# A change to a kernel

A Trainium2 kernel in raw Bass. Each change is traced through the code before it is run; then its result is given, and at the end why.

## The kernel

This version passes the check below. Parts that the changes do not touch are left out, as marked.

~~~python
from contextlib import ExitStack
import concourse.bass as bass
from concourse import mybir
ALU = mybir.AluOpType
ACT = mybir.ActivationFunctionType
F32 = mybir.dt.float32
BF16 = mybir.dt.bfloat16
U16 = mybir.dt.uint16
AX_X = mybir.AxisListType.X
P = 128
TB = 512
DMA = 16
EPS = 1e-5
Q_PART = (0, 0, 1, 0, 2, 1)
K_PART = (0, 1, 0, 2, 0, 1)
ALIBI = 4
def project(nc, dram, T, C, H):
    NT = T // TB
    KC = C // P
    MQK = 2 * C // P
    SUB = TB // P
    D = C // H
    G = H // 4
    SCALE = float(D) ** -0.5
    assert NT % 2 == 0 and 2 * D == 32
    with ExitStack() as ctx:
        def sb(name, shape, dt):
            return ctx.enter_context(nc.sbuf_tensor(name, shape, dt))
        def sem(name):
            return ctx.enter_context(nc.semaphore(name))
        xT = sb("xT", [P, 2, KC, TB], F32)
        w_qkv = sb("w_qkv", [P, KC, 3 * C], F32)
        b_qk = sb("b_qk", [P, MQK], F32)
        b_qk_scaled = sb("b_qk_scaled", [P, MQK], F32)
        b_v = sb("b_v", [P, C], F32)
        full = sb("full", [P, 2, TB], F32)
        rest = sb("rest", [P, 2, TB], F32)
        parts = sb("parts", [P, 4, 3, TB], BF16)
        v_ones = sb("v_ones", [P, 2, SUB, G, 4, 2, D], F32)
        qk_psum = ctx.enter_context(nc.psum_tensor("qk_psum", [P, MQK, TB], F32))
        v_psum = ctx.enter_context(nc.psum_tensor("v_psum", [P, SUB // 2, 2, C], F32))
        w_loaded = sem("w_loaded")
        x_loaded = [sem("x_loaded_0"), sem("x_loaded_1")]
        bias_ready = sem("bias_ready")
        ones_ready = sem("ones_ready")
        qk_ready = sem("qk_ready")
        v_ready = sem("v_ready")
        full_ready = sem("full_ready")
        step_done = sem("step_done")
        parts_ready = sem("parts_ready")
        parts_stored = [sem(f"parts_stored_{i}") for i in range(4)]
        v_sb_ready = sem("v_sb_ready")
        v_stored = [sem("v_stored_0"), sem("v_stored_1")]
        waits_passed = sem("waits_passed")
        block = ctx.enter_context(nc.Block())
        @block.sync
        def _(sp):
# ... lines 58 to 68 stand in the diff
            pe.wait_ge(w_loaded, 3 * DMA)
            with pe.Fori(0, NT // 2) as i:
                for u in range(2):
                    pe.wait_ge(x_loaded[u], DMA * i + DMA)
                    for m in range(MQK):
                        pe.wait_ge(full_ready, 2 * MQK * i + MQK * u + m + 1)
                        for k in range(KC):
                            mm = nc.tensor.matmul(qk_psum[:, m, :], w_qkv[:, k, m * P:(m + 1) * P],
                                                  xT[:, u, k, :], start=k == 0, stop=k == KC - 1)
                        mm.then_inc(qk_ready, 1)
                    pe.wait_ge(v_sb_ready, 2 * i + u + 1)
                    for s in range(SUB):
                        for k in range(KC):
                            mm = nc.tensor.matmul(v_psum[:, s // 2, s % 2, :], xT[:, u, k, s * P:(s + 1) * P],
                                                  w_qkv[:, k, 2 * C:3 * C], start=k == 0, stop=k == KC - 1)
                    mm.then_inc(v_ready, 1)
        @block.scalar
        def _(act):
            act.sem_inc(full_ready, MQK)
            act.wait_ge(bias_ready, 1)
            with act.Fori(0, NT // 2) as i:
                for u in range(2):
                    for m in range(MQK):
                        n = MQK * u + m
# ... lines 93 to 99 stand in the diff
                                             bias=b_qk_scaled[:, m:m + 1], scale=scale).then_inc(full_ready, 1)
        @block.vector
        def _(dve):
            dve.sem_inc(parts_ready, 2)
            dve.sem_inc(v_sb_ready, 1)
            nc.vector.memset(v_ones[:], 1.0).then_inc(ones_ready, 1)
            dve.wait_ge(w_loaded, 3 * DMA)
            h = MQK // 2
            nc.vector.tensor_scalar_mul(b_qk_scaled[:, 0:h], b_qk[:, 0:h], SCALE)
            nc.vector.tensor_copy(b_qk_scaled[:, h:MQK], b_qk[:, h:MQK]).then_inc(bias_ready, 1)
            dve.wait_ge(ones_ready, 1)
            with dve.Fori(0, NT // 2) as i:
                for u in range(2):
                    for m in range(MQK):
                        n = MQK * u + m
                        dve.wait_ge(full_ready, 2 * MQK * i + n + 1 + MQK)
                        nc.vector.tensor_sub(rest[:, m % 2], full[:, m % 2], parts[:, m, 0]).then_inc(step_done, 1)
                        dve.wait_ge(step_done, 4 * MQK * i + 2 * n + 1)
                        nc.vector.tensor_copy(parts[:, m, 1], rest[:, m % 2]).then_inc(step_done, 1)
# ... lines 119 to 125 stand in the diff
                            v_psum[:, s // 2, s % 2, :].rearrange("p (h d) -> p h d", d=D),
                            b_v[:].rearrange("p (h d) -> p h d", d=D))
# ... lines 128 to 173 stand in the diff
    SUB = TB // P
    D = C // H
# ... lines 176 to 195 stand in the diff
        def ps(name, shape, dt):
            return ctx.enter_context(nc.psum_tensor(name, shape, dt))
# ... lines 198 to 204 stand in the diff
        ident = sb("ident", [P, P], BF16)
        chunk_max = sb("chunk_max", [P, NT, 16, 4], F32)
        row_max = sb("row_max", [P, NT, 16], F32)
        neg_parts = sb("neg_parts", [P, NT, 2, 16], BF16)
        neg_rows = sb("neg_rows", [32, NT, P], BF16)
        acc = sb("acc", [P, 2, TB], F32)
        recip = sb("recip", [P, 2, TB], F32)
        recip_y = sb("recip_y", [P, 2, TB], F32)
        y_out = sb("y_out", [P, 2, TB], F32)
        max_psum = ps("max_psum", [P, 2, 2 * TB], F32)
        score_psum = ps("score_psum", [P, SLOTS, TB], F32)
# ... lines 216 to 226 stand in the diff
        max_loaded = sem("max_loaded")
        scores_ready = sem("scores_ready")
        exp_done = sem("exp_done")
        pv_done = sem("pv_done")
        acc_copied = sem("acc_copied")
        norm_step = sem("norm_step")
        norm_ready = sem("norm_ready")
        y_ready = sem("y_ready")
        y_stored = [sem("y_stored_0"), sem("y_stored_1")]
        waits_passed = sem("waits_passed")
        block = ctx.enter_context(nc.Block())
        def load_q(sp, g, c):
            sp.dma_start(Qs[0:ALIBI, c], dram["alibi_q"].rearrange("(g j) r (n t) -> g n r j t", j=4, t=TB)[g, c]
                         ).then_inc(q_loaded[c], DMA)
# ... lines 241 to 391 stand in the diff
                    nc.vector.tensor_scalar_mul(neg_parts[:, tb, 0], row_max[:, tb], -1.0).then_inc(small_done, 1)
                    dve.wait_ge(small_done, small + 2)
# ... lines 394 to 441 stand in the diff
    KC = C // P
    KF = F // P
    G = H // 4
    D = C // H
    with ExitStack() as ctx:
        def sb(name, shape, dt):
            return ctx.enter_context(nc.sbuf_tensor(name, shape, dt))
        def ps(name, shape, dt):
            return ctx.enter_context(nc.psum_tensor(name, shape, dt))
        def sem(name):
            return ctx.enter_context(nc.semaphore(name))
        w_proj = sb("w_proj", [P, G, C], F32)
        b_proj = sb("b_proj", [P, C], F32)
        w1 = sb("w1", [P, KC, F], F32)
        w2 = sb("w2", [P, KC, F], F32)
        w3 = sb("w3", [P, KF, F], F32)
        w4 = sb("w4", [P, KF, F], F32)
        w5 = sb("w5", [P, KF, C], F32)
        scales = sb("scales", [P, 4, KF], F32)
        s5 = sb("s5", [P, C], F32)
        ident = sb("ident_f", [P, P], F32)
        minus_half = sb("minus_half", [P, SUB], F32)
        yT = sb("yT", [P, G, TB], F32)
        x = sb("x", [P, SUB, C], F32)
        z = sb("z", [P, SUB, C], F32)
        x1 = sb("x1", [P, SUB, C], F32)
        out_sb = sb("out_sb", [P, SUB, C], F32)
        x1T = sb("x1T", [P, KC, TB], F32)
        gate = sb("gate", [P, 2, TB], F32)
        hid = sb("hid", [P, 2, KF, TB], F32)
        stats = sb("stats", [P, SUB, 6], F32)
        moments = sb("moments", [P, SUB, 2], F32)
        var_eps = sb("var_eps", [P, SUB], F32)
        rstd = sb("rstd", [P, SUB], F32)
        row_psum = ps("row_psum", [P, 2, TB], F32)
        hid_psum = ps("hid_psum", [P, 4, TB], F32)
        w_loaded = sem("w_loaded_f")
        zeroed = sem("zeroed")
        y_loaded = sem("y_loaded")
        x_loaded = sem("x_loaded_f")
        proj_ready = sem("proj_ready")
        z_ready = sem("z_ready")
        stat_step = sem("stat_step")
        var_ready = sem("var_ready")
        rstd_ready = sem("rstd_ready")
        x1_ready = sem("x1_ready")
        turned = sem("turned")
        x1T_ready = sem("x1T_ready")
        hid_ready = sem("hid_ready")
        gate_ready = sem("gate_ready")
        up_ready = sem("up_ready")
        gelu_ready = sem("gelu_ready")
        down_ready = sem("down_ready")
        z2_ready = sem("z2_ready")
        sum_step = sem("sum_step")
        out_ready = sem("out_ready")
        out_stored = sem("out_stored")
        waits_passed = sem("waits_passed")
        block = ctx.enter_context(nc.Block())
        HT = 4 * KF
        W_DMAS = 4 + 1 + 5 + 2 + 1
        @block.sync
        def _(sp):
            sp.wait_ge(zeroed, 1)
            for j in range(4):
                sp.dma_start(w_proj[32 * j:32 * j + D], dram["w_proj"].rearrange("(g j d) n -> j d g n", j=4, d=D)[j]
                             ).then_inc(w_loaded, DMA)
            sp.dma_start(b_proj[:], dram["b_proj"]).then_inc(w_loaded, DMA)
            sp.dma_start(ident[:], dram["ident_f"]).then_inc(w_loaded, DMA)
            for w, name in ((w1, "w1T"), (w2, "w2T"), (w3, "h1T"), (w4, "h2T"), (w5, "w3T")):
                sp.dma_start(w[:], dram[name].rearrange("(k p) n -> p k n", p=P)).then_inc(w_loaded, DMA)
            sp.dma_start(scales[:], dram["scales"]).then_inc(w_loaded, DMA)
            sp.dma_start(s5[:], dram["s5"]).then_inc(w_loaded, DMA)
            with sp.Fori(0, NT) as i:
                sp.wait_ge(proj_ready, SUB * i)
                sp.dma_start(yT[:], dram["yT"].rearrange("g p (n t) -> n p g t", t=TB)[i]).then_inc(y_loaded, DMA)
                sp.wait_ge(z_ready, SUB * i)
                sp.dma_start(x[:], dram["x"].rearrange("(n s p) c -> n p s c", s=SUB, p=P)[i]).then_inc(x_loaded, DMA)
        @block.gpsimd
        def _(pool):
# ... lines 522 to 524 left out
            dst = dram["out"].rearrange("(n s p) c -> n p s c", s=SUB, p=P)
            with pool.Fori(0, NT) as i:
# ... lines 527 to 530 left out
                pool.sem_inc(waits_passed, 1)
# ... lines 532 to 534 left out
        def _(pe):
            pe.wait_ge(w_loaded, W_DMAS * DMA)
            with pe.Fori(0, NT) as i:
                pe.wait_ge(y_loaded, DMA * i + DMA)
                for s in range(SUB):
# ... lines 540 to 543 left out
                    for g in range(G):
                        mm = nc.tensor.matmul(row_psum[:, s % 2, 0:C], yT[:, g, s * P:(s + 1) * P], w_proj[:, g, :],
                                              start=g == 0, stop=g == G - 1)
                    mm.then_inc(proj_ready, 1)
                pe.wait_ge(z_ready, SUB * i + SUB)
                for s in range(SUB):
                    pe.wait_ge(x1_ready, SUB * i + s + 1)
                    for k in range(KC):
                        mm = nc.tensor.transpose(row_psum[:, k, s * P:(s + 1) * P], x1[:, s, k * P:(k + 1) * P], ident[:])
                mm.then_inc(turned, 1)
                pe.wait_ge(x1T_ready, KC * i + KC)
                for m in range(KF):
                    for t, w in enumerate((w1, w2)):
# ... lines 557 to 561 left out
                        for k in range(KC):
                            mm = nc.tensor.matmul(hid_psum[:, n % 4, :], w[:, k, m * P:(m + 1) * P], x1T[:, k, :],
                                                  start=k == 0, stop=k == KC - 1)
                        mm.then_inc(hid_ready, 1)
                for lay, w in enumerate((w3, w4)):
                    src = hid[:, lay]
                    for m in range(KF):
# ... lines 569 to 573 left out
                        for k in range(KF):
# ... lines 575 to 578 left out
                            mm = nc.tensor.matmul(hid_psum[:, n % 4, :], w[:, k, m * P:(m + 1) * P], src[:, k, :],
                                                  start=k == 0, stop=k == KF - 1)
                        mm.then_inc(hid_ready, 1)
                for s in range(SUB):
                    if s >= 2:
                        pe.wait_ge(z2_ready, SUB * i + s - 1)
                    for k in range(KF):
                        if s == 0:
                            pe.wait_ge(gelu_ready, 2 * KF * i + KF + k + 1)
                        mm = nc.tensor.matmul(row_psum[:, s % 2, 0:C], hid[:, 0, k, s * P:(s + 1) * P], w5[:, k, :],
                                              start=k == 0, stop=k == KF - 1)
                    mm.then_inc(down_ready, 1)
        @block.scalar
        def _(act):
            act.wait_ge(w_loaded, W_DMAS * DMA)
            with act.Fori(0, NT) as i:
                act.wait_ge(turned, i + 1)
                for k in range(KC):
                    nc.scalar.activation(x1T[:, k], row_psum[:, k], ACT.Copy).then_inc(x1T_ready, 1)
# ... lines 598 to 612 left out
        def _(dve):
            dve.wait_ge(w_loaded, W_DMAS * DMA)
            with dve.Fori(0, NT) as i:
                def layer_norm(src, dst, ready, half):
                    base = 2 * SUB * 2 * i + 2 * SUB * half
                    for s in range(SUB):
                        nc.vector.bn_stats(stats[:, s], src[:, s]).then_inc(stat_step, 1)
                    dve.wait_ge(stat_step, base + SUB)
                    dve.sem_inc(waits_passed, 1)
# ... lines 622 to 626 left out
                    for s in range(SUB):
                        nc.vector.tensor_scalar(dst[:, s], src[:, s], moments[:, s, 0:1], rstd[:, s:s + 1],
                                                ALU.subtract, ALU.mult).then_inc(ready, 1)
                dve.wait_ge(x_loaded, DMA * i + DMA)
# ... lines 631 to 640 left out
                for m in range(KF):
                    dve.wait_ge(gate_ready, KF * i + m + 1)
                    dve.wait_ge(hid_ready, HT * i + 2 * m + 2)
                    nc.vector.scalar_tensor_tensor(out=hid[:, 0, m], in0=hid_psum[:, (2 * m + 1) % 4],
                                                   scalar=scales[:, 1, m:m + 1], in1=gate[:, m % 2],
                                                   op0=ALU.mult, op1=ALU.mult).then_inc(up_ready, 1)
# ... lines 647 to 656 left out
def build(nc, dram, T, C, H, F):
    project(nc, dram, T, C, H)
    attention(nc, dram, T, C, H)
    ffn(nc, dram, T, C, H, F)
def kernel(**inputs):
# ... lines 662 to 666 left out
    T, C = x.shape
    H = 16
# ... lines 669 to 679 left out
    alibi_k = np.stack([pos % 128, pos - pos % 128, np.ones(T), np.ones(T)])
    alibi_q = np.stack([slope + 0 * pos, slope + 0 * pos, -slope * (pos % 128), -slope * (pos - pos % 128)], axis=1)
    future = np.where(np.arange(128)[None, :] > np.arange(128)[:, None], -1e30, 0.0)
    arrays = {
        "x": x,
        "xT": np.ascontiguousarray(x.T),
# ... lines 686 to 698 left out
        "ident": bf16_bits(np.eye(128)),
        "future": bf16_bits(future),
        "alibi_k": bf16_bits(alibi_k),
# ... lines 702 to 704 left out
    dram = {}
    for name, a in arrays.items():
        ap = nc.dram_tensor(name + "_dram", a.shape, _mybir.dt.from_np(a.dtype), kind="ExternalInput").ap()
        dram[name] = ap.bitcast(_mybir.dt.bfloat16) if a.dtype == np.uint16 else ap
    dram["parts"] = nc.dram_tensor("parts_dram", (3, 2 * C, T), _mybir.dt.bfloat16, kind="Internal").ap()
    dram["v_ones"] = nc.dram_tensor("v_ones_dram", (H // 4, 128, T // 128, 128), _mybir.dt.float32, kind="Internal").ap()
    dram["yT"] = nc.dram_tensor("yT_dram", (H // 4, 128, T), _mybir.dt.float32, kind="Internal").ap()
    dram["out"] = nc.dram_tensor("out_dram", (T, C), _mybir.dt.float32, kind="ExternalOutput").ap()
    build(nc, dram, T, C, H, F)
    r = run_bass_kernel_spmd(nc, [{k + "_dram": v for k, v in arrays.items()}], core_ids=[0])
    return r.results[0]["out_dram"].reshape(1, T, C)
~~~

## The check

Each version is built for the chip and then run in the instruction-level simulator with its race detector on. The run must end, and the outputs must be finite and agree with the reference within bounds. A version can fail by a data race, a semaphore race, a deadlock, NaN or inf, wrong values, a read of memory that it has not written, or a refusal by the build. The simulator fills memory that was never written with NaN and refuses most reads of bytes that still belong to an earlier tile.

## Change 1, to the kernel above

~~~diff
--- before.py
+++ after.py
@@ -58,11 +58,26 @@
             sp.dma_start(w_qkv[:], dram["w_attn"].rearrange("(k p) n -> p k n", p=P)).then_inc(w_loaded, DMA)
             sp.dma_start(b_qk[:], dram["b_qk"]).then_inc(w_loaded, DMA)
             sp.dma_start(b_v[:], dram["b_v"]).then_inc(w_loaded, DMA)
-            x_src = dram["xT"].rearrange("(k p) (n t) -> n p k t", p=P, t=TB)
+            for stored in (*parts_stored, *v_stored):
+                sp.sem_inc(stored, 1)
+            part_dst = dram["parts"].rearrange("c (m p) (n t) -> n m p c t", p=P, t=TB)
+            v_dst = dram["v_ones"].rearrange("g p (n s) e -> n g p s e", s=SUB)
             with sp.Fori(0, NT // 2) as i:
                 for u in range(2):
-                    sp.wait_ge(v_ready, 2 * i + u + 1)
-                    sp.dma_start(xT[:, u], x_src[2 * i + u]).then_inc(x_loaded[u], DMA)
+                    for m in range(MQK):
+                        sp.wait_ge(parts_ready, 2 * MQK * i + MQK * u + m + 3)
+                        sp.sem_inc(waits_passed, 1)
+                        sp.dma_start(part_dst[2 * i + u, m], parts[:, m]).then_inc(parts_stored[m], DMA)
+                    sp.wait_ge(v_sb_ready, 2 * i + u + 2)
+                    sp.sem_inc(waits_passed, 1)
+                    for g in range(G):
+                        sp.dma_start(v_dst[2 * i + u, g],
+                                     v_ones[:, u, :, g].rearrange("p s j c d -> p s (j c d)")
+                                     ).then_inc(v_stored[u], DMA)
+            for m in range(MQK):
+                sp.wait_ge(parts_stored[m], DMA * NT + 1)
+            for u in range(2):
+                sp.wait_ge(v_stored[u], DMA * G * NT // 2 + 1)
         @block.tensor
         def _(pe):
             pe.sem_inc(v_ready, 2)
@@ -93,7 +108,7 @@
                         scale = SCALE if m < MQK // 2 else 1.0
                         act.wait_ge(qk_ready, 2 * MQK * i + n + 1)
                         act.wait_ge(parts_ready, 2 * MQK * i + n + 1)
-                        act.wait_ge(parts_stored[m], 2 * DMA * i + DMA * u)
+                        act.wait_ge(parts_stored[m], 2 * DMA * i + DMA * u + 1)
                         nc.scalar.activation(full[:, m % 2], qk_psum[:, m, :], ACT.Identity,
                                              bias=b_qk_scaled[:, m:m + 1], scale=scale)
                         nc.scalar.activation(parts[:, m, 0], qk_psum[:, m, :], ACT.Identity,
@@ -119,7 +134,7 @@
                         dve.wait_ge(step_done, 4 * MQK * i + 2 * n + 2)
                         nc.vector.tensor_sub(parts[:, m, 2], rest[:, m % 2], parts[:, m, 1]).then_inc(parts_ready, 1)
                     dve.wait_ge(v_ready, 2 * i + u + 3)
-                    dve.wait_ge(v_stored[u], DMA * G * i)
+                    dve.wait_ge(v_stored[u], DMA * G * i + 1)
                     for s in range(SUB):
                         add = nc.vector.tensor_add(
                             v_ones[:, u, s, :, :, 0, :].rearrange("p g j d -> p (g j) d"),
@@ -128,46 +143,49 @@
                     add.then_inc(v_sb_ready, 1)
         @block.gpsimd
         def _(pool):
-            part_dst = dram["parts"].rearrange("c (m p) (n t) -> n m p c t", p=P, t=TB)
-            v_dst = dram["v_ones"].rearrange("g p (n s) e -> n g p s e", s=SUB)
+            x_src = dram["xT"].rearrange("(k p) (n t) -> n p k t", p=P, t=TB)
             with pool.Fori(0, NT // 2) as i:
                 for u in range(2):
-                    for m in range(MQK):
-                        pool.wait_ge(parts_ready, 2 * MQK * i + MQK * u + m + 3)
-                        pool.sem_inc(waits_passed, 1)
-                        pool.dma_start(part_dst[2 * i + u, m], parts[:, m]).then_inc(parts_stored[m], DMA)
-                    pool.wait_ge(v_sb_ready, 2 * i + u + 2)
+                    pool.wait_ge(v_ready, 2 * i + u + 1)
                     pool.sem_inc(waits_passed, 1)
-                    for g in range(G):
-                        pool.dma_start(v_dst[2 * i + u, g],
-                                       v_ones[:, u, :, g].rearrange("p s j c d -> p s (j c d)")
-                                       ).then_inc(v_stored[u], DMA)
-            for m in range(MQK):
-                pool.wait_ge(parts_stored[m], DMA * NT)
-            for u in range(2):
-                pool.wait_ge(v_stored[u], DMA * G * NT // 2)
+                    pool.dma_start(xT[:, u], x_src[2 * i + u]).then_inc(x_loaded[u], DMA)
 def plan(NT, SUB):
     LEAD = 3
-    steps = [(tb, sb) for tb in range(NT) for sb in range(SUB * (tb + 1))]
-    first_step = [SUB * SUB * 0 + sum(SUB * (b + 1) for b in range(tb)) for tb in range(NT + 1)]
-    chunks = [-(-(tb + 1) // 2) for tb in range(NT)]
-    units = [(tb, u, j, c) for tb in range(NT) for c in range(chunks[tb]) for u in range(SUB) for j in range(4)]
-    last_unit = [sum(16 * chunks[b] for b in range(tb + 1)) for tb in range(NT)]
-    width = [min(8, SUB * tb + u + 1 - 8 * c) for tb, u, _, c in units]
-    total = [0]
-    for w in width:
-        total.append(total[-1] + w)
-    units_before = []
-    for n in range(len(steps) + 1):
-        tb = max([b for b in range(NT) if first_step[b] - LEAD <= n], default=0)
-        if tb == NT - 1:
-            units_before.append(len(units))
-            continue
-        a, b = first_step[tb] - LEAD, first_step[tb + 1] - LEAD
-        done, due = total[last_unit[tb]], total[last_unit[tb + 1]]
-        goal = done + (due - done) * (n - a) / (b - a)
-        units_before.append(next(k for k in range(len(total)) if total[k] >= goal - 1e-9))
-    return steps, first_step, chunks, units, last_unit, units_before
+    PE_COLUMN, DVE_COLUMN, DVE_FIXED = 1 / 2.4, 1 / 0.96, 60.0
+    steps = [(p, tb, s) for p in range(2) for tb in range(NT) for s in range(SUB * (tb + 1))]
+    first_step = [n for n, (_, _, s) in enumerate(steps) if s == 0] + [len(steps)]
+    chunks = [-(-SUB * (tb + 1) // 8) for tb in range(NT)]
+    ring, unit_left = [], []
+    late = []
+    for p in range(2):
+        for tb in range(NT):
+            for c in range(chunks[tb]):
+                for u in range(SUB):
+                    for j in range(4):
+                        if len(late) and late[0][0] == len(ring):
+                            ring.append(("turn", late.pop(0)[1]))
+                        last = (c, u, j) == (chunks[tb] - 1, SUB - 1, 3)
+                        ring.append(("unit", (p, tb, u, j, c, last)))
+            late.append((len(ring) + 2, NT * p + tb))
+    ring.append(("turn", late.pop(0)[1]))
+    ring_before, r, pe, dve = [], 0, 0.0, 0.0
+    for n in range(len(steps)):
+        start = r
+        while r < len(ring):
+            kind, what = ring[r]
+            k = what if kind == "turn" else NT * what[0] + what[1]
+            if first_step[k] > n + LEAD and dve > pe + 1000:
+                break
+            if kind == "unit":
+                w = min(8, SUB * what[1] + what[2] + 1 - 8 * what[4]) * P
+                pe = max(pe, dve - 2000) + w * PE_COLUMN
+                dve = max(dve, pe) + w * DVE_COLUMN + DVE_FIXED
+            r += 1
+        ring_before.append((start, r))
+        _, tb, s = steps[n]
+        pe += 8 * PE_COLUMN * (TB - P * max(0, s - SUB * tb))
+    assert r == len(ring)
+    return steps, first_step, chunks, ring, ring_before
 def attention(nc, dram, T, C, H):
     NT = T // TB
     NB = T // P
@@ -176,20 +194,12 @@
     G = H // 4
     QK_ROWS = ALIBI + len(Q_PART) * D
     ROWS = QK_ROWS + 2
-    steps, first_step, chunks, units, last_unit, units_before = plan(NT, SUB)
-    NSTEP, NTILE, NUNIT = len(steps), 4 * len(steps), len(units) + NT
+    steps, first_step, chunks, ring, ring_before = plan(NT, SUB)
+    NSTEP, NTILE, NRING, NTB = len(steps), 4 * len(steps), len(ring), 2 * NT
     SLOTS = 3
     PSLOTS = 12
-    assert NTILE % SLOTS == 0 and NTILE % PSLOTS == 0 and NUNIT % 2 == 0 and ROWS <= P
-    ring = []
-    for k, unit in enumerate(units):
-        for tb in range(NT):
-            if k == last_unit[tb] + 2:
-                ring.append(("turn", tb))
-        ring.append(("unit", k))
-    ring.append(("turn", NT - 1))
-    place = {what: r for r, what in enumerate(ring)}
-    ring_before = [place[("unit", k)] if k < len(units) else len(ring) for k in units_before]
+    LAG = 2
+    assert NTILE % SLOTS == 0 and NTILE % PSLOTS == 0 and NRING % 2 == 0 and ROWS <= P
     with ExitStack() as ctx:
         def sb(name, shape, dt):
             return ctx.enter_context(nc.sbuf_tensor(name, shape, dt))
@@ -198,7 +208,7 @@
         def sem(name):
             return ctx.enter_context(nc.semaphore(name))
         Qs = sb("Qs", [P, NT, 4, TB], BF16)
-        Ks = sb("Ks", [P, NT, 4, TB], BF16)
+        Ks = sb("Ks", [P, 2, NT, 4, TB], BF16)
         Vs = sb("Vs", [P, NB, 4, 2 * D], F32)
         probs = sb("probs", [P, PSLOTS, TB], F32)
         future = sb("future", [P, P], BF16)
@@ -216,11 +226,10 @@
         y_psum = ps("y_psum", [P, TB], F32)
         const_loaded = sem("const_loaded")
         q_loaded = [sem(f"q_loaded_{c}") for c in range(NT)]
-        k_loaded = [sem(f"k_loaded_{c}") for c in range(NT)]
+        k_loaded = [[sem(f"k_loaded_{p}_{c}") for c in range(NT)] for p in range(2)]
         v_loaded = [sem(f"v_loaded_{c}") for c in range(NT)]
         ring_ready = sem("ring_ready")
         ring_free = sem("ring_free")
-        chunks_done = sem("chunks_done")
         small_done = sem("small_done")
         neg_ready = sem("neg_ready")
         neg_rows_ready = sem("neg_rows_ready")
@@ -241,151 +250,174 @@
             for n, part in enumerate(Q_PART):
                 src = dram["parts"][part].rearrange("(a g j d) (n t) -> a g n d j t", a=2, j=4, d=D, t=TB)
                 sp.dma_start(Qs[ALIBI + n * D:ALIBI + (n + 1) * D, c], src[0, g, c]).then_inc(q_loaded[c], DMA)
-        def load_k(sp, g, c):
+        def load_k(sp, g, p, c):
             for n, part in enumerate(K_PART):
                 src = dram["parts"][part].rearrange("(a g j d) (n t) -> a g n d j t", a=2, j=4, d=D, t=TB)
-                sp.dma_start(Ks[ALIBI + n * D:ALIBI + (n + 1) * D, c], src[1, g, c]).then_inc(k_loaded[c], DMA)
+                sp.dma_start(Ks[ALIBI + n * D:ALIBI + (n + 1) * D, p, c], src[1, g, c]).then_inc(k_loaded[p][c], DMA)
         def load_v(sp, g, c):
             sp.dma_start(Vs[:, SUB * c:SUB * (c + 1)].rearrange("p s j e -> p s (j e)"),
                          dram["v_ones"][g, :, SUB * c:SUB * (c + 1), :]).then_inc(v_loaded[c], DMA)
         Q_DMAS, K_DMAS = 1 + len(Q_PART), len(K_PART)
+        CONST_DMAS = 2 + 4 * 2 * 2
         @block.sync
         def _(sp):
             sp.dma_start(ident[:], dram["ident"]).then_inc(const_loaded, DMA)
             sp.dma_start(future[:], dram["future"]).then_inc(const_loaded, DMA)
-            for j in range(4):
-                sp.dma_start(Ks[0:ALIBI, :, j], dram["alibi_k"].rearrange("r (n t) -> r n t", t=TB)
-                             ).then_inc(const_loaded, DMA)
-                sp.dma_start(Ks[QK_ROWS:ROWS, :, j], dram["alibi_k"][2:4].rearrange("r (n t) -> r n t", t=TB)
-                             ).then_inc(const_loaded, DMA)
+            for p in range(2):
+                for j in range(4):
+                    sp.dma_start(Ks[0:ALIBI, p, :, j], dram["alibi_k"].rearrange("r (n t) -> r n t", t=TB)
+                                 ).then_inc(const_loaded, DMA)
+                    sp.dma_start(Ks[QK_ROWS:ROWS, p, :, j], dram["alibi_k"][2:4].rearrange("r (n t) -> r n t", t=TB)
+                                 ).then_inc(const_loaded, DMA)
             for c in range(NT):
                 load_q(sp, 0, c)
-                load_k(sp, 0, c)
+                load_k(sp, 0, 0, c)
                 load_v(sp, 0, c)
-            with sp.Fori(0, G - 1) as g:
+            for c in range(NT):
+                load_k(sp, 1, 1, c)
+            def next_q(i, p, g):
                 for c in range(NT):
-                    sp.wait_ge(scores_ready, NTILE * g + 4 * first_step[c + 1])
-                    load_q(sp, g + 1, c)
+                    sp.wait_ge(scores_ready, NTILE * i + 4 * first_step[NT * p + c + 1])
+                    load_q(sp, g, c)
+            def next_v(i, p, g):
                 for c in range(NT):
-                    n = first_step[NT - 1] + SUB * (c + 1)
-                    sp.wait_ge(scores_ready, NTILE * g + 4 * n)
-                    load_k(sp, g + 1, c)
-                    sp.wait_ge(pv_done, NSTEP * g + n + 3)
-                    load_v(sp, g + 1, c)
+                    n = first_step[NT * p + NT - 1] + SUB * (c + 1)
+                    sp.wait_ge(pv_done, NSTEP * i + n + PSLOTS // 4)
+                    load_v(sp, g, c)
+            with sp.Fori(0, G // 2 - 1) as i:
+                next_q(i, 0, 2 * i + 1)
+                next_v(i, 0, 2 * i + 1)
+                for c in range(NT):
+                    load_k(sp, 2 * i + 2, 0, c)
+                next_q(i, 1, 2 * i + 2)
+                next_v(i, 1, 2 * i + 2)
+                for c in range(NT):
+                    load_k(sp, 2 * i + 3, 1, c)
+            next_q(G // 2 - 1, 0, G - 1)
+            next_v(G // 2 - 1, 0, G - 1)
         @block.tensor
         def _(pe):
-            pe.sem_inc(pv_done, 3)
-            pe.wait_ge(const_loaded, 10 * DMA)
-            def max_unit(g, r):
-                kind, k = ring[r]
-                pe.wait_ge(ring_free, NUNIT * g + r + 1)
+            pe.sem_inc(pv_done, PSLOTS // 4)
+            pe.wait_ge(const_loaded, CONST_DMAS * DMA)
+            def ring_entry(i, r):
+                kind, what = ring[r]
+                pe.wait_ge(ring_free, NRING * i + r + 1)
                 if kind == "turn":
-                    pe.wait_ge(neg_ready, NT * g + k + 1)
+                    pe.wait_ge(neg_ready, NTB * i + what + 1)
                     nc.tensor.transpose(max_psum[0:32, r % 2, 0:P // 2].bitcast(BF16),
-                                        neg_parts[:, k].rearrange("p c n -> p (c n)"), ident[:]).then_inc(ring_ready, 1)
+                                        neg_parts[:, what % NT].rearrange("p c n -> p (c n)"), ident[:]
+                                        ).then_inc(ring_ready, 1)
                     return
-                tb, u, j, c = units[k]
-                if k == 0 or units[k - 1][0] != tb:
-                    pe.wait_ge(q_loaded[tb], Q_DMAS * DMA * g + Q_DMAS * DMA)
-                    pe.wait_ge(k_loaded[tb], K_DMAS * DMA * g + K_DMAS * DMA)
+                p, tb, u, j, c, _ = what
+                if (u, j, c) == (0, 0, 0):
+                    pe.wait_ge(q_loaded[tb], Q_DMAS * DMA * (2 * i + p + 1))
+                    pe.wait_ge(k_loaded[p][tb], K_DMAS * DMA * (i + 1))
                 q_block = Qs[0:QK_ROWS, tb, j, u * P:(u + 1) * P]
                 end = (SUB * tb + u + 1) * P
                 for s in range(8 * P * c, min(8 * P * (c + 1), end), TB):
                     w = min(TB, end - s)
                     diag = s + w == end
                     out = max_psum[:, r % 2, s - 8 * P * c:s - 8 * P * c + w]
-                    mm = nc.tensor.matmul(out, q_block, Ks[0:QK_ROWS, s // TB, j, 0:w], start=True, stop=not diag)
+                    mm = nc.tensor.matmul(out, q_block, Ks[0:QK_ROWS, p, s // TB, j, 0:w], start=True, stop=not diag)
                     if diag:
                         mm = nc.tensor.matmul(out[:, w - P:w], ident[:], future[:], start=False, stop=True)
                 mm.then_inc(ring_ready, 1)
-            def score_tile(g, n, j):
-                tb, s = steps[n]
+            def score_tile(i, n, j):
+                p, tb, s = steps[n]
                 skip = max(0, s - SUB * tb) * P
                 e = 4 * n + j
                 out = score_psum[:, e % SLOTS, 0:TB - skip]
                 diag = s >= SUB * tb
-                pe.wait_ge(exp_done, NTILE * g + e + 1)
-                mm = nc.tensor.matmul(out, Ks[0:ROWS, s // SUB, j, (s % SUB) * P:(s % SUB + 1) * P],
+                pe.wait_ge(exp_done, NTILE * i + e + 1)
+                mm = nc.tensor.matmul(out, Ks[0:ROWS, p, s // SUB, j, (s % SUB) * P:(s % SUB + 1) * P],
                                       Qs[0:ROWS, tb, j, skip:TB], start=True, stop=not diag)
                 if diag:
                     mm = nc.tensor.matmul(out[:, 0:P], future[:], ident[:], start=False, stop=True)
                 mm.then_inc(scores_ready, 1)
-            def weigh(g, n):
-                tb, s = steps[n]
+            def weigh(i, n):
+                p, tb, s = steps[n]
                 skip = max(0, s - SUB * tb) * P
                 if s == 0:
-                    pe.wait_ge(acc_copied, NT * g + tb + 1)
+                    pe.wait_ge(acc_copied, NTB * i + NT * p + tb + 1)
                 if s == SUB * tb:
-                    pe.wait_ge(v_loaded[tb], DMA * g + DMA)
-                pe.wait_ge(exp_done, NTILE * g + 4 * n + 4 + SLOTS)
+                    pe.wait_ge(v_loaded[tb], DMA * (2 * i + p + 1))
+                pe.wait_ge(exp_done, NTILE * i + 4 * n + 4 + SLOTS)
                 for j in range(4):
                     mm = nc.tensor.matmul(y_psum[32 * j:32 * j + 32, skip:TB], Vs[:, s, j, :],
                                           probs[:, (4 * n + j) % PSLOTS, 0:TB - skip],
                                           start=s == 0, stop=s == SUB * (tb + 1) - 1)
                 mm.then_inc(pv_done, 1)
-            with pe.Fori(0, G) as g:
-                for r in range(ring_before[0]):
-                    max_unit(g, r)
+            with pe.Fori(0, G // 2) as i:
                 for n in range(NSTEP):
-                    tb, s = steps[n]
-                    a, b = ring_before[n], ring_before[n + 1]
-                    mid = (a + b + 1) // 2
+                    p, tb, s = steps[n]
+                    a, b = ring_before[n]
+                    mid = (a + b + 1) // 2 if n else b
+                    for r in range(a, mid):
+                        ring_entry(i, r)
                     if s == 0:
-                        pe.wait_ge(max_loaded, 2 * DMA * NT * g + 2 * DMA * (tb + 1))
-                    score_tile(g, n, 0)
-                    score_tile(g, n, 1)
-                    for r in range(a, mid):
-                        max_unit(g, r)
-                    if n:
-                        weigh(g, n - 1)
-                    score_tile(g, n, 2)
+                        pe.wait_ge(max_loaded, 2 * DMA * (NTB * i + NT * p + tb + 1))
+                    score_tile(i, n, 0)
+                    score_tile(i, n, 1)
+                    if n >= LAG:
+                        weigh(i, n - LAG)
+                    score_tile(i, n, 2)
                     for r in range(mid, b):
-                        max_unit(g, r)
-                    score_tile(g, n, 3)
-                weigh(g, NSTEP - 1)
+                        ring_entry(i, r)
+                    score_tile(i, n, 3)
+                for n in range(NSTEP - LAG, NSTEP):
+                    weigh(i, n)
         @block.scalar
         def _(act):
             act.sem_inc(exp_done, SLOTS)
             act.sem_inc(acc_copied, 1)
-            def take_sums(g, tb):
-                act.wait_ge(pv_done, NSTEP * g + first_step[tb + 1] + 3)
-                if tb >= 2:
-                    act.wait_ge(y_ready, NT * g + tb - 1)
-                else:
-                    act.wait_ge(y_ready, NT * g)
-                nc.scalar.activation(acc[:, tb % 2], y_psum[:], ACT.Copy).then_inc(acc_copied, 1)
-            with act.Fori(0, G) as g:
+            for b in range(2):
+                act.sem_inc(y_stored[b], 1)
+            y_dst = dram["yT"].rearrange("g p (n t) -> g n p t", t=TB)
+            def store_y(i, k):
+                act.wait_ge(y_ready, NTB * i + k + 3)
+                act.dma_start(y_dst[2 * i + k // NT, k % NT], y_out[:, k % 2]).then_inc(y_stored[k % 2], DMA)
+            def take_sums(i, k):
+                act.wait_ge(pv_done, NSTEP * i + first_step[k + 1] + PSLOTS // 4)
+                act.wait_ge(y_ready, NTB * i + k + 1)
+                nc.scalar.activation(acc[:, k % 2], y_psum[:], ACT.Copy).then_inc(acc_copied, 1)
+                if k >= 2:
+                    store_y(i, k - 2)
+            with act.Fori(0, G // 2) as i:
                 for n in range(NSTEP):
-                    tb, s = steps[n]
+                    p, tb, s = steps[n]
                     skip = max(0, s - SUB * tb) * P
-                    act.wait_ge(pv_done, NSTEP * g + n + 1)
+                    act.wait_ge(pv_done, NSTEP * i + n + 1)
                     for j in range(4):
                         e = 4 * n + j
-                        act.wait_ge(scores_ready, NTILE * g + e + 1)
+                        act.wait_ge(scores_ready, NTILE * i + e + 1)
                         nc.scalar.activation(probs[:, e % PSLOTS, 0:TB - skip], score_psum[:, e % SLOTS, 0:TB - skip],
                                              ACT.Exp).then_inc(exp_done, 1)
-                    if s == 0 and tb > 0:
-                        take_sums(g, tb - 1)
-                take_sums(g, NT - 1)
+                    if s == LAG - 1 and n >= LAG:
+                        take_sums(i, NT * p + tb - 1)
+                take_sums(i, NTB - 1)
+                store_y(i, NTB - 2)
+                store_y(i, NTB - 1)
+            for b in range(2):
+                act.wait_ge(y_stored[b], DMA * NT * (G // 2) + 1)
         @block.vector
         def _(dve):
             dve.sem_inc(ring_free, 2)
-            def reduce_unit(g, r):
-                kind, k = ring[r]
-                dve.wait_ge(ring_ready, NUNIT * g + r + 1)
+            def reduce_entry(i, r):
+                kind, what = ring[r]
+                dve.wait_ge(ring_ready, NRING * i + r + 1)
                 if kind == "turn":
-                    nc.vector.tensor_copy(neg_rows[:, k], max_psum[0:32, r % 2, 0:P // 2].bitcast(BF16)
+                    nc.vector.tensor_copy(neg_rows[:, what % NT], max_psum[0:32, r % 2, 0:P // 2].bitcast(BF16)
                                           ).then_inc(neg_rows_ready, 1)
-                    dve.wait_ge(neg_rows_ready, NT * g + k + 1)
+                    dve.wait_ge(neg_rows_ready, NTB * i + what + 1)
                     dve.sem_inc(ring_free, 1)
                     return
-                tb, u, j, c = units[k]
+                p, tb, u, j, c, last = what
                 w = min(8 * P, (SUB * tb + u + 1 - 8 * c) * P)
                 nc.vector.reduce_max(chunk_max[:, tb, 4 * j + u, c:c + 1], max_psum[:, r % 2, 0:w], AX_X
                                      ).then_inc(ring_free, 1)
-                if k + 1 == last_unit[tb]:
-                    small = 2 * (NT * g + tb)
-                    dve.wait_ge(ring_free, NUNIT * g + r + 3)
+                if last:
+                    small = 2 * (NTB * i + NT * p + tb)
+                    dve.wait_ge(ring_free, NRING * i + r + 3)
                     nc.vector.reduce_max(row_max[:, tb], chunk_max[:, tb, :, 0:chunks[tb]], AX_X
                                          ).then_inc(small_done, 1)
                     dve.wait_ge(small_done, small + 1)
@@ -394,48 +426,41 @@
                     nc.vector.scalar_tensor_tensor(out=neg_parts[:, tb, 1], in0=row_max[:, tb], scalar=-1.0,
                                                    in1=neg_parts[:, tb, 0], op0=ALU.mult, op1=ALU.subtract
                                                    ).then_inc(neg_ready, 1)
-            def norm(g, tb):
-                dve.wait_ge(acc_copied, NT * g + tb + 2)
-                nc.vector.reciprocal(recip[:, tb % 2], acc[:, tb % 2]).then_inc(norm_step, 1)
-                dve.wait_ge(norm_step, NT * g + tb + 1)
+            def norm(i, k):
+                dve.wait_ge(acc_copied, NTB * i + k + 2)
+                nc.vector.reciprocal(recip[:, k % 2], acc[:, k % 2]).then_inc(norm_step, 1)
+                dve.wait_ge(norm_step, NTB * i + k + 1)
                 dve.sem_inc(waits_passed, 1)
-                nc.vector.stream_shuffle(recip_y[:, tb % 2], recip[:, tb % 2],
-                                         [D + i % D for i in range(32)]).then_inc(norm_ready, 1)
-            with dve.Fori(0, G) as g:
-                for r in range(ring_before[0]):
-                    reduce_unit(g, r)
+                nc.vector.stream_shuffle(recip_y[:, k % 2], recip[:, k % 2],
+                                         [D + r % D for r in range(32)]).then_inc(norm_ready, 1)
+            with dve.Fori(0, G // 2) as i:
                 for n in range(NSTEP):
-                    tb, s = steps[n]
-                    for r in range(ring_before[n], ring_before[n + 1]):
-                        reduce_unit(g, r)
-                    if s == 1 and tb > 0:
-                        norm(g, tb - 1)
-                norm(g, NT - 1)
+                    p, tb, s = steps[n]
+                    for r in range(*ring_before[n]):
+                        reduce_entry(i, r)
+                    if s == LAG and n >= 4:
+                        norm(i, NT * p + tb - 1)
+                norm(i, NTB - 1)
         @block.gpsimd
         def _(pool):
-            y_dst = dram["yT"].rearrange("g p (n t) -> g n p t", t=TB)
-            def send_max(g, tb):
-                pool.wait_ge(neg_rows_ready, NT * g + tb + 1)
+            pool.sem_inc(y_ready, 2)
+            def send_max(i, k):
+                pool.wait_ge(neg_rows_ready, NTB * i + k + 1)
                 pool.sem_inc(waits_passed, 1)
                 for part in range(2):
-                    pool.dma_start(Qs[QK_ROWS + part:QK_ROWS + part + 1, tb].rearrange("p j t -> p (j t)"),
-                                   neg_rows[16 * part:16 * part + 16, tb]).then_inc(max_loaded, DMA)
-            def scale_y(g, tb):
-                pool.wait_ge(norm_ready, NT * g + tb + 1)
-                pool.wait_ge(y_stored[tb % 2], DMA * (NT // 2) * g + DMA * (tb // 2))
-                nc.gpsimd.tensor_tensor(y_out[:, tb % 2], acc[:, tb % 2], recip_y[:, tb % 2], ALU.mult
+                    pool.dma_start(Qs[QK_ROWS + part:QK_ROWS + part + 1, k % NT].rearrange("p j t -> p (j t)"),
+                                   neg_rows[16 * part:16 * part + 16, k % NT]).then_inc(max_loaded, DMA)
+            def scale_y(i, k):
+                pool.wait_ge(norm_ready, NTB * i + k + 1)
+                pool.wait_ge(y_stored[k % 2], DMA * (NT * i + k // 2) + 1)
+                nc.gpsimd.tensor_tensor(y_out[:, k % 2], acc[:, k % 2], recip_y[:, k % 2], ALU.mult
                                         ).then_inc(y_ready, 1)
-                pool.wait_ge(y_ready, NT * g + tb + 1)
-                pool.sem_inc(waits_passed, 1)
-                pool.dma_start(y_dst[g, tb], y_out[:, tb % 2]).then_inc(y_stored[tb % 2], DMA)
-            with pool.Fori(0, G) as g:
-                send_max(g, 0)
-                for tb in range(1, NT):
-                    send_max(g, tb)
-                    scale_y(g, tb - 1)
-                scale_y(g, NT - 1)
-            for b in range(2):
-                pool.wait_ge(y_stored[b], DMA * G * NT // 2)
+            with pool.Fori(0, G // 2) as i:
+                send_max(i, 0)
+                for k in range(1, NTB):
+                    send_max(i, k)
+                    scale_y(i, k - 1)
+                scale_y(i, NTB - 1)
 def ffn(nc, dram, T, C, H, F):
     NT = T // TB
     SUB = TB // P
~~~

### Trace

1. The hunks, in order.
 - `project`, sync: SP now stores `parts` and `v_ones`. It adds `sp.sem_inc(stored, 1)` on `parts_stored[0..3]` and `v_stored[0..1]`, and the final waits get `+ 1`.
 - `project`, scalar and vector: the waits on `parts_stored[m]` and `v_stored[u]` get `+ 1`.
 - `project`, gpsimd: Pool now loads `xT`, waiting on `v_ready`.
 - `plan`: steps run over two passes `p`. `ring` holds units and turns, and `ring_before` becomes (start, end) pairs from a small timing model.
 - `attention` setup: `Ks` gains a dimension of 2, `k_loaded` becomes `[p][c]`, `chunks_done` goes, and `LAG = 2` appears.
 - sync: `CONST_DMAS = 18`, with new orders `next_q`, `next_v`, `load_k`.
 - tensor: `ring_entry`, `score_tile` and `weigh` use the new counts; ring entries before `mid` move ahead of the `max_loaded` wait.
 - scalar: ACT now stores y (`store_y`), and `y_stored` gets a start of 1.
 - vector: `reduce_entry` and `norm` use the new counts.
 - gpsimd: `y_ready` starts at 2, and `scale_y` no longer stores.

2. `project`, loads. Pool does `pool.wait_ge(v_ready, 2 * i + u + 1)` and PE starts with `pe.sem_inc(v_ready, 2)`. At i=0, thresholds 1 and 2 are met by the start value. At i=1, u=0 the threshold is 3, met by the last V matmul of block 0, which is the final reader of `xT[:, 0]`. TensorE matmuls complete in program order, so the overwrite is ordered.

3. `project`, stores. For m=0 at i=0, SP waits `parts_ready >= 3`: start 2 plus the first `tensor_sub` into `parts[:, 0, 2]`. ACT rewrites `parts[:, 0]` at u=1 after `parts_stored[0] >= 17`, which is start 1 plus one full 16. Could the extra 1 let a wait pass at 15 of 16? It is included in every threshold, so the full 16 is still needed. For `v_stored`, at i=1 the threshold is 16·G+1, all G stores. The ends, `DMA * NT + 1` and `DMA * G * NT // 2 + 1`, match NT stores per m and G·NT/2 per u. These close.

4. Constants and sizes. H = 16 gives G = 4. Constant DMAs are 2 + 2·4·2 = 18, and `CONST_DMAS = 2 + 4 * 2 * 2` is 18. `NT % 2 == 0` in `project` means NT is at least 2. `Ks` grows by NT·4·512·2 bytes per partition, 8 KiB at NT=2. T is not printed, so no exact total is formed.

5. `plan`, step indices. With SUB=4, pass 0 gives steps (0,0,0..3), then (0,1,0..7). So `first_step[0] = 0` and `first_step[1] = 4` for every allowed NT.

6. `plan`, ring indices. tb=0 has `chunks[0] = 1`, so 1·4·4 = 16 units fill indices 0 to 15. Then `late.append((len(ring) + 2, NT * p + tb))` records (18, 0). With tb=1 the ring appends units at 16 and 17, and at length 18 it inserts `("turn", 0)`. So turn 0 sits at index 18, behind two units with k = 1.

7. Question: does the range for n=0 reach index 18? Each unit adds w/2.4 to `pe` after `max(pe, dve - 2000)`, and w/0.96 + 60 to `dve`.
 - u=0, w=128, four units: pe = 213, dve = 53 + 4·193.3 = 827.
 - u=1, w=256: pe = 640, dve = 827 + 4·326.7 = 2133.
 - u=2, w=384: dve = 2593, 3053, 3513, 3973. pe = 800, 960, 1053+160 = 1213, 1513+160 = 1673.
 - u=3, w=512: pe = 1973+213 = 2187 with dve = 4567; then 2780 and 5160; then 3373 and 5753; then 3967 and 6347.

 At r=16, k = 0·NT + 1 = 1. The test is `first_step[k] > n + LEAD and dve > pe + 1000`. The first half is 4 > 3, true. The second is 6347 > 4967, true. The loop breaks and `ring_before[0] = (0, 16)`. Turn 0 is outside.

8. PE trip for n=0. `mid = (a + b + 1) // 2 if n else b` gives mid = 16, so PE issues entries 0 to 15. Then s == 0 and PE runs `pe.wait_ge(max_loaded, 2 * DMA * (NTB * i + NT * p + tb + 1))`, which is 32 at i=0. The next entries, 16 and later, come only in the body of n=1, behind this wait in PE's program.

9. Who can raise `max_loaded`? Only `send_max`, with two DMAs of 16. `send_max(0, 0)` first does `pool.wait_ge(neg_rows_ready, NTB * i + k + 1)`, that is 1. The only increment is the DVE `tensor_copy` in the turn branch of `reduce_entry`, behind `dve.wait_ge(ring_ready, NRING * i + r + 1)` with r=18, that is 19. After entries 0 to 15 `ring_ready` is 16, and its only source is PE. `neg_rows_ready` and `max_loaded` get no start value in the changed blocks or at their printed declarations. PE waits for Pool, Pool for DVE, DVE for PE.

10. Could something stop the run before that wait? Entries 0 and 1 need `ring_free` 1 and 2, given by `dve.sem_inc(ring_free, 2)`; later ones follow each reduction. Entry 15 carries `last`, and its DVE wait is `NRING * i + r + 3` = 18 = 2 + 16, its own reduction included, so that passes. `q_loaded[0]` needs 7·16 and `k_loaded[0][0]` 6·16, both issued unconditionally before SP's loop. These pass.

11. The old plan as a comparison: at n=0 it had tb=0, a=-3, b=1, so its goal lay three quarters of the way through tb=1's work. The turn was then inside the first range. The new cutoff is exactly at the tb=1 boundary, so the two-unit delay of the turn becomes fatal.

12. Remaining places. K reloads: `next_v(i, 0, ...)` has waited `pv_done` for all of pass 0 before `load_k(sp, 2 * i + 2, 0, c)`, so old K is free; pass 1 is alike. Last `load_k` for p=1 at i = G//2-2 loads group G-1 = 3, as needed. V reload waits for the `weigh` of its last reader.

13. y path. `take_sums` at k waits `y_ready >= k+1` with start 2: k=2 needs 3, after `scale_y(0)` has read `acc[:, 0]`. `store_y(i, k)` waits k+3, start 2 plus k+1 products, all on Pool in order of k. `scale_y` at k=2 waits `y_stored[0] >= 17`, one full store plus the start. ACT issues `store_y(0)` after `take_sums(2)`, which needs no `scale_y(2)`. No cycle there.

14. Weighing. `project` closes, and `attention` stops at its first `max_loaded` wait for every allowed NT. The cycle comes from constants in `plan`, not from timing on the chip, so it is certain on every schedule. No output of attention is reached, so the forecast is a deadlock.

Verdict before the run: it deadlocks (chance of passing: 3 in 100).

### Result

The version deadlocked.

~~~text
DeadlockException: Deadlock detected!
simulate(): machine quiescent with 8 timeline(s) still parked — deadlock:
  Core 0: PE waits for PL, PL waits for DVE, DVE waits for PE.
  The program has branches, so an instruction said to be still to come may never run.
  Core 0: PE is stuck at I-20586 (FusedRegOps, just before kernel.py:332): max_loaded (Sem156) is 0 and must be >= 32. PL I-19613 (DMACopy, kernel.py:451) would add 16, but comes 1 instruction after I-19612, where PL is stuck; 31 more instructions would add to it.
  Core 0: PL is stuck at I-19612 (EventSemaphore, just before kernel.py:451): neg_rows_ready (Sem155) is 0 and must be >= 1. DVE I-16720 (TensorCopy, kernel.py:409) would add 1, but comes 3 instructions after I-16714, where DVE is stuck; 15 more instructions would add to it.
  Core 0: DVE is stuck at I-16714 (TensorReduce, kernel.py:416): ring_ready (Sem151) is 16 and must be >= 17. PE I-1076 (Matmult, kernel.py:323) adds 1 on each pass of its loop, and PE is stuck in that loop at I-20586; 655 more instructions would add to it.
  Core 0: SP is stuck at I-712 (DMACopy, kernel.py:248): scores_ready (Sem157) is 0 and must be >= 16. PE I-1165 (Matmult, kernel.py:335) would add 1, but comes 2 instructions after I-20586, where PE is stuck; 1151 more instructions would add to it.
  Core 0: ACT is stuck at I-10963 (Activation, kernel.py:393): scores_ready (Sem157) is 0 and must be >= 1. PE I-1165 (Matmu
~~~

## Trying a fix

Steps 6 to 9 found this: PE waits for `max_loaded` 32, Pool for `neg_rows_ready` 1. DVE already stops at entry 16 (`ring_ready` 16 of 17), before step 9's turn 18. Entries ahead of a turn need that turn's deadline. The printed message is cut in ACT's line.

~~~diff
--- before.py
+++ after.py
@@ -174,5 +174,5 @@
         while r < len(ring):
             kind, what = ring[r]
-            k = what if kind == "turn" else NT * what[0] + what[1]
+            k = next(w for e, w in ring[r:] if e == "turn")
             if first_step[k] > n + LEAD and dve > pe + 1000:
                 break
~~~

Entries 0 to 18 now carry k = 0, so step 0 covers (0, 19) with turn 0. At 19 the test 7801 > 6341 breaks, so turn 1 stays behind the first `max_loaded` wait. Later turns are forced three steps early, the two units in front included. Counts and memory stay unchanged. The remaining risk is a second fault hidden behind the first wait, in the reloads, the y stores or left-out lines; passing looks likelier than not. Chance of passing: 77 in 100.

The patched version passed the check.

The run confirms that step 0's share now reaches turn 0 and that nothing behind the first wait fails the check; the patched version was not run on a chip. The patch cures the fault and keeps the change. Units 16 and 17 now need block 1's q and k loads before the first scores. The `+ 2` in `late.append((len(ring) + 2, NT * p + tb))` was another place to mend.

## Why change 1 failed

An entry inherits the earliest deadline of anything behind it in its queue: PE takes the ring in order, so a unit in front of a turn is due when the turn is, whatever block the unit belongs to. The rule comes from the code, from each engine's program order and the semaphore counts. They would hang a chip too, on every schedule (not run).

The trace in hindsight. The forecast was right, by the real cause. Steps 6 to 9 decided it. Step 9 names the turn's own threshold, 19; the message finds DVE two entries earlier, at 17, in the same cycle. The simulator pass of the patched version shows no further fault in the stores, K reloads and y path of steps 3, 12 and 13; it settles nothing about the chip. No step rested on left-out lines.

To carry over. When a plan splits an engine's work into ranges, find the index of each entry that a later wait of the same engine depends on, delayed entries such as the turns included, and check that it falls in a range issued before that wait.
